# A change to a kernel

A Trainium2 kernel in raw Bass. Each change is traced through the code before it is run; then its result is given, and at the end why.

## The inputs

From the reference program:

~~~python
kernel_name = 'mk_pixart_seq_d1_seqx_r4_8f379d'
~~~

The reference program's inputs, by name, type and shape:

~~~text
x: float32 [8, 512, 256]
cond_1024: float32 [8, 256]
ctx_1024: float32 [8, 64, 256]
L0_xcond_ln_gamma: float32 [256]
L0_xcond_ln_beta: float32 [256]
L0_xcond_Wq: float32 [256, 256]
L0_xcond_Wk: float32 [256, 256]
L0_xcond_Wv: float32 [256, 256]
L0_xcond_router_W: float32 [768, 3]
L0_xcond_router_b: float32 [3]
L0_xcond_e_w1: float32 [3, 768, 512]
L0_xcond_e_b1: float32 [3, 512]
L0_xcond_e_w2: float32 [3, 512, 256]
L0_xcond_e_b2: float32 [3, 256]
L0_xcond_gate_w1: float32 [768, 256]
L0_xcond_gate_b1: float32 [256]
L0_xcond_gate_w2: float32 [256, 256]
L0_xcond_gate_b2: float32 [256]
L0_xcond_out_w: float32 [256, 256]
L0_xcond_out_b: float32 [256]
~~~

## The kernel

This version passes the check below. Parts that the changes do not touch are left out, as marked.

~~~python
from contextlib import ExitStack
import concourse.bass as bass
from concourse import mybir
F32 = mybir.dt.float32
F32R = mybir.dt.float32r
ALU = mybir.AluOpType
ACT = mybir.ActivationFunctionType
AX_X = mybir.AxisListType.X
PART = 128
LN_EPS = 1e-05
SPLIT_PASSES = ((0, 0), (0, 1), (1, 0))
HI, LO = 0, 1
def build(nc, x, cond, ctx, ln_gamma, ln_beta, Wq, Wk, Wv, router_W, router_b,
          e_w1, e_b1, e_w2, e_b2, gate_w1, gate_b1, gate_w2, gate_b2, out_w, out_b, out):
    B, T, H = x.shape
    NP = ctx.shape[1]
    E, _, R = e_w1.shape
    KC = H // PART
    NT = T // PART
    GB = H // PART
    EB = R // PART
    NB = GB + E * EB
    NCOL = NB * PART
    RP = 4
    TURN0 = 2
    NPAIR = B // 2
    assert 2 * NP == PART and B * NP == 512 and T == 512 and KC == 2
    FIRST = [0] + [GB + EB * e for e in range(E)]
    COUNT = [GB] + [EB] * E
    COLS = [slice(f * PART, (f + n) * PART) for f, n in zip(FIRST, COUNT)]
    NG = 1 + E
    GROUP_OF = [g for g in range(NG) for _ in range(COUNT[g])]
    STATS_SLOT = 7
    QUADS = 4
    QROWS = PART // QUADS
    assert QUADS * KC * QROWS == H
    LAG = 2
    SLOTS = B * NB
    EARLY = 2
    es = ExitStack()
    with es:
        def sb(name, shape, dt=F32):
            return es.enter_context(nc.sbuf_tensor(name, shape, dt))
        def sem(name):
            return es.enter_context(nc.semaphore(name))
        xn = sb("xn", [PART, NT, H])
        NJ = T // QROWS
        xq = sb("xq", [PART, NJ, H // QUADS])
        quad = sb("quad", [PART, NJ, H // QUADS])
        xhat0 = quad[:, :, :].rearrange("p j c -> p (j c)").rearrange("p (t h) -> p t h", t=NT)
        quad_blocks = quad[:, :, :].rearrange("p j (k a) -> p k j a", k=KC)
        xq_blocks = xq[:, :, :].rearrange("p j (k a) -> p k j a", k=KC)
        w1n = sb("w1n", [PART, 2, KC, NCOL], F32R)
        VCOL = RP + NCOL
        VCOLS = [slice(RP + c.start if g else 0, RP + c.stop) for g, c in enumerate(COLS)]
        vw_pair = sb("vw_pair", [PART, 2, VCOL], F32R)
        vw = sb("vw", [PART, 2, VCOL], F32R)
        w2 = sb("w2", [PART, 2, E * EB, H], F32R)
        gw2 = sb("gw2", [PART, 2, GB, H], F32R)
        SC = NP + RP
        qkr = sb("qkr", [PART, 2, KC, B, SC], F32R)
        HRING = 3
        h = sb("h", [PART, HRING, 2, T], F32R)
        warm = h[:, HRING - 1, LO, 0:2 * PART]
        hf = sb("hf", [PART, 2, T])
        nx = sb("nx", [PART, 2, 2, KC, T], F32R)
        nxf = sb("nxf", [PART, KC, T])
        nxf_blocks = nxf[:, :, :].rearrange("p k (j b) -> p k j b", b=QROWS)
        sm_d = sb("sm_d", [PART, NT, SC])
        sm_e = sb("sm_e", [PART, NT, SC])
        wcat = sb("wcat", [PART, NT, 2, NP], F32R)
        wT = sb("wT", [PART, 2, T], F32R)
        b2o = sb("b2o", [PART, KC, E])
        gb2_half = sb("gb2_half", [PART, KC])
# ... lines 75 to 81 stand in the diff
        router_rows = hf[0:RK, 0, PART:PART + E * PART]
        gw2_raw = hf[:, 1, :].rearrange("p (k n) -> p k n", k=GB)
        cols = sb("cols", [PART, NROWS])
        C_B1, C_GAMMA, C_BETA = 0, NB, NB + KC
        C_B2 = C_BETA + KC
        C_COND = C_B2 + E * KC
        C_GB2 = C_COND + B * KC
        C_OUTB = C_GB2 + KC
        zb = sb("zb", [PART, NB, B])
        wr = sb("wr", [PART, 3 * KC, RP])
        rb_bc = sb("rb_bc", [8, E])
        lb = sb("lb", [8, RP])
        lb_diag = sb("lb_diag", [8, B, RP])
        lb_bc = sb("lb_bc", [PART, B, RP])
        stats = sb("stats", [PART, NT, 6])
        mv = sb("mv", [PART, NT, 2])
        ve = sb("ve", [PART, NT])
        rstd = sb("rstd", [PART, NT])
        minus_half = sb("minus_half", [PART, NT])
        red = sb("red", [PART, 3, NT])
        red3 = sb("red3", [PART, 4, NT])
        lgn = sb("lgn", [PART, NT, RP])
        lg = sb("lg", [PART, NT, RP])
        lgd = sb("lgd", [PART, NT, RP])
        lge = sb("lge", [PART, NT, RP])
        ph = sb("ph", [PART, QROWS])
        phT = sb("phT", [PART, QROWS])
        ph_et = ph[:, 0:E * NT].rearrange("p (e t) -> p t e", t=NT)
        xhat_dram = nc.dram_tensor("xhat_dram", [T, H], F32, kind="Internal").ap()
        prob_dram = nc.dram_tensor("prob_dram", [E, T], F32, kind="Internal").ap()
        raw = ExitStack()
        w1v = raw.enter_context(nc.sbuf_tensor("w1v", [PART, KC, VCOL], F32))
        vT = raw.enter_context(nc.sbuf_tensor("vT", [PART, KC, B * NP], F32))
        STAGES = 3
        stage = raw.enter_context(nc.sbuf_tensor("stage", [PART, STAGES, KC, 512], F32))
# ... lines 117 to 128 left out
        p_bc = [work[:, 3072:3584], p_bc12[:, 0, :], p_bc12[:, 1, :]]
# ... lines 130 to 137 left out
        vT_lo = sb("vT_lo", [PART, KC, B * NP], F32R)
# ... lines 139 to 145 left out
        vT_hi = work_hi[:, KC * VGATE:KC * VGATE + KC * (B * NP - PART)] \
            .rearrange("p (k n) -> p k n", k=KC)
        VSPLITS = ("w1v1", "w1v2", "w1v3", "w1v0", "vT")
        VSPLIT = {n: i + 1 for i, n in enumerate(VSPLITS)}
        bank = [es.enter_context(nc.psum_tensor(f"bank{i}", [PART, 512], F32)) for i in range(8)]
# ... lines 151 to 154 left out
        ZB, AB, MB = (0, 1, 2), (3, 4, 5), (6, 7)
        s_x = sem("s_x")
        s_xhw, s_xhr, s_turn, s_xq = (sem(n) for n in ("s_xhw", "s_xhr", "s_turn", "s_xq"))
        s_pw, s_pbc, s_phc = sem("s_pw"), sem("s_pbc"), sem("s_phc")
        s_rows, s_ctx, s_wk, s_wq, s_wv = (sem(n) for n in ("s_rows", "s_ctx", "s_wk", "s_wq", "s_wv"))
        s_wr, s_ow, s_owq, s_gw2 = (sem(n) for n in ("s_wr", "s_ow", "s_owq", "s_gw2"))
        s_w1v = [sem(f"s_w1v{c}") for c in range(NG)]
        s_stage = [sem(f"s_stage{i}") for i in range(STAGES)]
        s_dup = [sem(f"s_dup{c}") for c in range(NG)]
        s_out = sem("s_out")
        s_pool0 = sem("s_pool0")
        s_prep = sem("s_prep")
        s_warm = sem("s_warm")
        s_pv = sem("s_pv")
        s_pa = sem("s_pa")
        s_w1hi, s_w1lo = sem("s_w1hi"), sem("s_w1lo")
        s_gwhi, s_gwlo = sem("s_gwhi"), sem("s_gwlo")
        s_zbc = sem("s_zbc")
        s_zb = sem("s_zb")
        s_b2p, s_b2o = sem("s_b2p"), sem("s_b2o")
        s_vwp, s_phi, s_plo = sem("s_vwp"), sem("s_phi"), sem("s_plo")
        s_vhi, s_vlo = sem("s_vhi"), sem("s_vlo")
        s_ewT, s_ewc = sem("s_ewT"), sem("s_ewc")
        s_fold, s_fhi, s_flo = sem("s_fold"), sem("s_fhi"), sem("s_flo")
        s_ve, s_rstd, s_xhat = sem("s_ve"), sem("s_rstd"), sem("s_xhat")
# ... lines 180 to 185 stand in the diff
        s_h = sem("s_h")
        s_hlo = sem("s_hlo")
        s_w2 = sem("s_w2")
        s_acc = sem("s_acc")
        s_comb = sem("s_comb")
        s_tg = sem("s_tg")
        s_gate, s_tgp, s_pair, s_base = (sem(n) for n in ("s_gate", "s_tgp", "s_pair", "s_base"))
        s_y, s_yq, s_xb = sem("s_y"), sem("s_yq"), sem("s_xb")
        s_o = sem("s_o")
        s_vc = sem("s_vc")
        blk = es.enter_context(nc.Block())
        staged = [("n", 0), ("c", 0), ("n", 1), ("c", 1), ("w2", 0), ("n", 2), ("c", 2), ("w2", 1),
                  ("n", 3), ("c", 3), ("w2", 2)]
        assert NG == 4
        def stage_of(kind, g):
            u = staged.index((kind, g))
            transfers = sum(QUADS if k == "n" else 1 for k, _ in staged[u % STAGES:u + 1:STAGES])
            return u % STAGES, (s_stage[u % STAGES], 16 * transfers)
        FIRST_PLAN = {2: ["vwp2", "ewT0", "split2"], 3: ["fold0"], 4: ["zb2"], 5: ["ewT1"],
                      6: ["xT", "split3"], 7: ["fold1"], 8: ["vwp3", "zb3", "vsplit1"], 9: ["ewT2", "vsplit2"], 10: ["sc"],
                      11: ["fold2", "vsplit3"], 12: ["wt", "vsplit0"], 13: ["lg"]}
        SECOND_PLAN = {0: ["vsplit4"], 3: ["nx", "vwp0"], 4: ["vwp1"], 5: ["sc"], 7: ["vwp2"], 8: ["wt"], 10: ["lg"],
                       11: ["vwp3"]}
        EVEN_PLAN = {1: ["nx"], 5: ["sc"], 8: ["wt"], 10: ["lg"]}
        ODD_PLAN = {1: ["nx"],2: ["vwp0"],3: ["vwp1"],  5: ["sc"],  7: ["vwp2"],8: ["wt"], 10: ["lg"], 11: ["vwp3"]}
        def plan(engine, b, j, when):
            nxt = b + 1
            at = FIRST_PLAN if b == 0 else SECOND_PLAN if b == 1 else ODD_PLAN if b % 2 == 1 else EVEN_PLAN
            steps = []
            for now in at.get(j, ()) if nxt < B else ():
                name = now.rstrip("0123456789")
                n = int(now[len(name):] or 0)
                args, pre, post = {
                    "xT": ((nxt,), {"act": ["nx_hi"], "dve": ["nx_full", "nx_lo"]}, {}),
                    "nx": ((nxt,), {"act": ["nx_hi"], "dve": ["nx_lo"]}, {}),
                    "sc": ((nxt,), {"act": ["cross", "exp"], "dve": ["score_max"]}, {"dve": ["weights"]}),
                    "wt": ((nxt,), {"act": ["wT_copy"]}, {}),
                    "lg": ((nxt,), {"act": ["exp_router"], "dve": ["router_max"]}, {"dve": ["router_prob"]}),
                    "vwp": (((b + 1) // 2, n), {"act": ["pair_hi"], "dve": ["pair_lo"]}, {}),
                    "ewT": ((n,), {"act": ["ew_copy"]}, {}),
                    "fold": ((n,), {"act": ["fold_hi"], "dve": ["fold_lo"]}, {}),
                    "zb": ((n,), {"dve": ["z_bias"]}, {}),
                    "split": ((n,), {}, {"act": ["w1_hi"], "dve": ["w1_lo"]}),
                    "vsplit": ((n,), {}, {"act": ["v_hi"], "dve": ["v_lo"]}),
                }[name]
                if engine == "pe":
                    steps += [(name, *args)] if when == "pre" and "split" not in name and name != "nx" else []
                else:
# ... lines 234 to 239 stand in the diff
                if b == 0 and j in (1, 2):
                    steps.append(("stats" if j == 1 else "normalise", 1))
                if b >= 1 and j == 3:
                    steps.append(("y_turn", b - 1))
                if b + 2 < B and j in (STATS_SLOT, STATS_SLOT + 2):
                    steps.append(("stats" if j == STATS_SLOT else "normalise", b + 2))
                if 1 <= b < B - 2 and j == NB - 1:
                    steps.append(("x_turn", b + 2))
                if b == 1 and j == 2:
                    steps.append(("x_turn", 2))
            return steps
        def run_plan(steps, engine, b, j, when):
            for name, *args in plan(engine, b, j, when):
                steps[name](*args)
        PREP = {n: i + 1 for i, n in enumerate(
            ("wkT", "wqT", "gT", "pT0", "pT1", "qk0", "cols", "qk1", "lb", "vT0", "lb_bc", "vT1"))}
        PV = {n: i + 1 for i, n in enumerate(("wkT", "pT0", "cols", "qk0", "lb", "qk1", "lb_bc"))}
        PA = {n: i + 1 for i, n in enumerate(("wqT", "gT", "pT1", "qk0", "qk1", "vT0", "vT1"))}
        def score_parts(half):
            return bank[MB[half]][:, 0:4 * SC].rearrange("p (t a n) -> p t a n", t=2, a=2)
        def quad_rows(v):
            return v.rearrange("(q k a) -> k q a", k=KC, a=QROWS)
        def quad_cols(m):
            return m.rearrange("p (q k a) -> p k q a", k=KC, a=QROWS)
        small = {"gate_b1": (C_B1, gate_b1.rearrange("(r c) -> r c", c=PART)),
# ... lines 265 to 277 left out
        def load_rows(eng, name):
            first, src = small[name]
            dst = rows[first:first + src.shape[0], :]
# ... lines 281 to 283 left out
        def quad_view(tokens, q):
            cols = slice(q * (H // QUADS), (q + 1) * (H // QUADS))
            return tokens.rearrange("(j b) h -> b j h", b=QROWS)[:, :, cols]
        def half_tokens(m):
            return slice(m * NJ // KC, (m + 1) * NJ // KC)
# ... lines 289 to 291 left out
        def _(sp):
# ... lines 293 to 317 left out
            def store_p(b):
# ... lines 319 to 322 left out
                for q in range(QUADS):
                    part = slice(q * QROWS, (q + 1) * QROWS)
                    sp.dma_start(rows_et[:, part], phT[q * QROWS:q * QROWS + E * NT, :]).then_inc(s_pw, 16)
            def load_p(b):
# ... lines 327 to 332 left out
                sp.dma_start(p_bc12[:, :, :].rearrange("p e t -> p (e t)"),
                             prob_dram[1:E].rearrange("e t -> (e t)").partition_broadcast(PART)).then_inc(s_pbc, 16)
            def first_layer(g, part):
                w = gate_w1 if g == 0 else e_w1[g - 1]
                return w[part * H:(part + 1) * H, :]
            def square(w):
                return w.rearrange("(k p) n -> p k n", p=PART)
            def load_w1v(g):
                sp.dma_start(w1v[:, :, RP + COLS[g].start:RP + COLS[g].stop], square(first_layer(g, 1))).then_inc(s_w1v[g], 16)
# ... lines 342 to 365 left out
            def load_vw(b, g):
                sp.wait_ge(s_plo, NG * (b // 2) + g + 1)
                sp.wait_ge(s_phi, NG * (b // 2) + g + 1)
                if b >= 1:
                    sp.wait_ge(s_z, NB * (b - 1) + FIRST[g] + COUNT[g])
                r = NP * (b % 2)
                for half in range(2):
                    sp.dma_start(vw[NP * half:NP * (half + 1), :, VCOLS[g]].bitcast(F32),
                                 vw_pair[r:r + NP, :, VCOLS[g]].bitcast(F32)).then_inc(s_dup[g], 16)
# ... lines 375 to 439 left out
        def _(pe):
            readers = {}
            def take(i, last_reader=None):
                if i in readers:
                    pe.wait_ge(*readers[i])
                readers[i] = last_reader
                return bank[i]
            def split_product(dst, pairs, first=True, last=True):
                n = len(pairs) * len(SPLIT_PASSES)
                i = 0
                for lhs, rhs in pairs:
                    for a, c in SPLIT_PASSES:
                        mm = pe.matmul(dst, lhs(a), rhs(c), start=first and i == 0, stop=last and i == n - 1)
                        i += 1
                return mm
            def x_transpose(b):
                pe.wait_ge(s_xhat, b + 1)
                for k in range(KC):
                    dst = take(MB[k], (s_nf, KC * b + k + 1))
                    for t in range(NT):
                        mm = pe.transpose(dst[:, t * PART:(t + 1) * PART], xhat0[:, t, k * PART:(k + 1) * PART],
                                          ident[:, :])
                mm.then_inc(s_xT, 1)
            def nx_lhs(b, k, t):
                return lambda part: nx[:, b % 2, part, k, t * PART:(t + 1) * PART]
            def scores(b):
                pe.wait_ge(s_nlo, KC * (b + 1))
                pe.wait_ge(s_nhi, KC * (b + 1))
                for t in range(NT):
                    if t % 2 == 0:
                        dst = take(MB[t // 2], (s_s, 2 * b + t // 2 + 1))
                    o = dst[:, (t % 2) * 2 * SC:(t % 2 + 1) * 2 * SC]
                    for k in range(KC):
                        pe.matmul(o, nx_lhs(b, k, t)(HI), qkr[:, :, k, b, :], start=k == 0, stop=False,
                                  skip_group_check=True)
                        mm = pe.matmul(o[:, 0:SC], nx_lhs(b, k, t)(LO), qkr[:, HI, k, b, :], start=False,
                                       stop=k == KC - 1, skip_group_check=True)
                mm.then_inc(s_sc, 1)
            def w_transpose(b):
# ... lines 479 to 481 left out
                dst = take(MB[1], (s_wT, b + 1))
                for t in range(NT):
                    mm = pe.transpose(dst[:, t * PART:(t + 1) * PART].bitcast(F32R),
                                      wcat[:, t, :, :].rearrange("p a n -> p (a n)"), ident_r[:, :])
                mm.then_inc(s_wt, 1)
            def logits(b):
                pe.wait_ge(s_wT, b + 1)
                pe.wait_ge(s_dup[0], 32 * (b + 1))
                dst = take(MB[1], (s_lgin, b + 1))
                for t in range(NT):
                    mm = pe.matmul(dst[:, 2 * t * RP:2 * (t + 1) * RP], wT[:, b % 2, t * PART:(t + 1) * PART],
                                   vw[:, :, 0:RP], start=True, stop=True)
                mm.then_inc(s_lg, 1)
            def pair_product(pair, g):
                pe.wait_ge(s_w1v[g], 16)
                done = (s_plo, NG * pair + g + 1)
                dst = take((PAIR_BANK if pair else FIRST_PAIR_BANK)[g], done)
# ... lines 499 to 501 left out
                if pair == 0:
                    for k in range(KC):
                        mm = pe.matmul(dst[:, 0:n], vT[:, k, 0:PART], w1v[:, k, VCOLS[g]],
                                       start=k == 0, stop=k == KC - 1)
                else:
# ... lines 507 to 510 left out
                    first = (pair - 1) * PART
                    v = (vT_hi[:, :, first:first + PART], vT_lo[:, :, PART + first:2 * PART + first])
                    w = (w1v_hi[g], w1v_lo[:, :, VCOLS[g]])
                    mm = split_product(dst[:, 0:n], [(lambda part, k=k: v[part][:, k, :],
                                                      lambda part, k=k: w[part][:, k, :]) for k in range(KC)])
                mm.then_inc(s_vwp, 1)
            def w2_transpose(e):
# ... lines 518 to 520 left out
                for k in range(KC):
                    dst = take(MB[k], (s_ewc, KC * e + k + 1))
                    for i in range(EB):
                        mm = pe.transpose(dst[:, i * PART:(i + 1) * PART], raw[:, i, k * PART:(k + 1) * PART],
                                          ident[:, :])
                mm.then_inc(s_ewT, 1)
            def w2_fold(e):
                pe.wait_ge(s_ewc, KC * (e + 1))
                pe.wait_ge(s_owq, KC)
                for i in range(EB):
                    if i % 2 == 0:
                        dst = take(MB[i // 2], (s_flo, 2 * e + i // 2 + 1))
                    for k in range(KC):
                        mm = pe.matmul(dst[:, (i % 2) * H:(i % 2 + 1) * H], ewT[:, k, i * PART:(i + 1) * PART],
                                       ow_raw[:, k, :], start=k == 0, stop=k == KC - 1)
                    if i % 2 == 1:
                        mm.then_inc(s_fold, 1)
            def anchor_product(g):
                i, arrived = stage_of("c", g)
                pe.wait_ge(*arrived)
                dst = take(ZBIAS_BANK[g], (s_zb, g + 1))
                for c in range(COUNT[g]):
                    for k in range(KC):
                        mm = pe.matmul(dst[:, c * B:(c + 1) * B], stage[:, i, k, c * PART:(c + 1) * PART],
                                       cols[:, C_COND + k:C_COND + B * KC:KC], start=k == 0, stop=k == KC - 1)
                mm.then_inc(s_zbc, 1)
            def b2_product():
                pe.wait_ge(s_owq, KC)
                pe.wait_ge(s_pv, PV["cols"])
                dst = take(B2_BANK, (s_b2o, 1))
                for m in range(KC):
                    for k in range(KC):
                        mm = pe.matmul(dst[:, m * E:(m + 1) * E], ow_raw[:, k, m * PART:(m + 1) * PART],
                                       cols[:, C_B2 + k:C_B2 + E * KC:KC], start=k == 0, stop=k == KC - 1)
                mm.then_inc(s_b2p, 1)
            steps = {"xT": x_transpose, "sc": scores, "wt": w_transpose, "lg": logits, "vwp": pair_product,
                     "ewT": w2_transpose, "fold": w2_fold, "zb": anchor_product}
            done = 0
            def prep(name, mm):
                nonlocal done
                done += 1
                assert PREP[name] == done
                mm.then_inc(s_prep, 1)
            def product(name, i, reader, lhs, rhs, n=B * NP, m=PART):
                dst = take(i, reader)
                for k in range(KC):
                    mm = pe.matmul(dst[0:m, 0:n], lhs(k), rhs(k), start=k == 0, stop=k == KC - 1)
                prep(name, mm)
            def turn(name, i, reader, raw):
                dst = take(i, reader)
                for j in range(KC):
                    for k in range(KC):
                        mm = pe.transpose(dst[:, j * H + k * PART:j * H + (k + 1) * PART],
                                          raw[:, k, j * PART:(j + 1) * PART], ident[:, :])
                prep(name, mm)
            def keep_busy(n):
                for _ in range(n):
                    pe.matmul(bank[7][:, 0:2 * PART], warm[:, 0:PART], warm, start=True, stop=True)
# ... lines 579 to 582 left out
            turn("wkT", 0, (s_pv, PV["wkT"]), wk_raw)
# ... lines 584 to 586 left out
            pe.wait_ge(s_pv, PV["wkT"])
            pe.wait_ge(s_pa, PA["wqT"])
            dst = take(4, (s_pa, PA["gT"]))
            for j in range(KC):
                for k in range(KC):
                    mm = pe.matmul(dst[:, j * H:(j + 1) * H], wkT[:, k, j * PART:(j + 1) * PART], wqT[:, k, :],
                                   start=k == 0, stop=k == KC - 1)
            prep("gT", mm)
            pe.wait_ge(s_ctx, 16)
            for k in range(KC):
                dst = take(2 + k, (s_pv, PV["pT0"]) if k == 0 else (s_pa, PA["pT1"]))
                for t in range(4):
                    mm = pe.transpose(dst[:, t * PART:(t + 1) * PART], ctx_raw[:, t, k * PART:(k + 1) * PART],
                                      ident[:, :])
                prep(f"pT{k}", mm)
            keep_busy(4)
            def keys(i):
                product(f"qk{i}", i, (s_pv, PV[f"qk{i}"]),
                        lambda j: gT[:, j, i * PART:(i + 1) * PART], lambda j: pT[:, j, :])
            def values(j):
                product(f"vT{j}", 2 + j, (s_pa, PA[f"vT{j}"]), lambda k: wv_raw[:, k, j * PART:(j + 1) * PART],
                        lambda k: pT[:, k, :])
            pe.wait_ge(s_pa, PA["gT"])
            pe.wait_ge(s_pv, PV["pT0"])
            pe.wait_ge(s_pa, PA["pT1"])
            keys(0)
            pe.wait_ge(s_rows, 16 * ROW_LOADS)
            dst = take(5, (s_pv, PV["cols"]))
            pe.transpose(dst[:, 0:NROWS], rows, ident[0:NROWS, 0:NROWS])
            for e in range(E):
                mm = pe.transpose(dst[:, NROWS + e * RK:NROWS + (e + 1) * RK], router_rows[:, e:E * PART:E],
                                  ident[0:RK, 0:RK])
            prep("cols", mm)
            keys(1)
            x_transpose(0)
            pe.wait_ge(s_pv, PV["cols"])
            product("lb", 5, (s_pv, PV["lb"]), lambda k: cols[:, C_COND + k:C_COND + B * KC:KC],
                    lambda k: wr[:, 2 * KC + k, :], n=RP, m=B)
# ... lines 625 to 631 stand in the diff
            pe.wait_ge(s_pool0, 7)
            scores(0)
            anchor_product(0)
            pe.wait_ge(s_pa, PA["vT1"])
            pair_product(0, 0)
            pair_product(0, 1)
            def first_layer_nx(s):
                b, j = divmod(s, NB)
                g = GROUP_OF[j]
                if b == 0 and j == FIRST[g]:
                    pe.wait_ge(s_w1hi, g + 1)
                    pe.wait_ge(s_w1lo, g + 1)
                if j == 0:
                    pe.wait_ge(s_nlo, KC * (b + 1))
# ... lines 646 to 653 stand in the diff
                if j == 0:
                    pe.wait_ge(s_wT, b + 1)
                if j == FIRST[g]:
                    pe.wait_ge(s_dup[g], 32 * (b + 1))
                for part in (HI, LO):
                    mm = pe.matmul(bank[ZB[s % 3]][:, :], vw[:, part, RP + j * PART:RP + (j + 1) * PART],
                                   wT[:, b % 2, :], start=False, stop=part == LO)
                mm.then_inc(s_z, 1)
            def second_layer(s):
                b, j = divmod(s, NB)
                g = GROUP_OF[j]
                c = j - FIRST[g]
                pe.wait_ge(s_hlo, s + 1)
                if b == 0 and g == 0 and c == 0:
                    pe.wait_ge(s_gwhi, GB)
                    pe.wait_ge(s_gwlo, GB)
                if b == 0 and g > 0 and c % 2 == 0:
                    pe.wait_ge(s_flo, 2 * (g - 1) + c // 2 + 1)
                    pe.wait_ge(s_fhi, 2 * (g - 1) + c // 2 + 1)
                for m in range(KC):
                    u = 2 * (NG * b + g) + m
                    if c == 0:
                        take(AB[u % 3], (s_tg, 2 * b + m + 1) if g == 0 else (s_comb, 2 * (E * b + g - 1) + m + 1))
                    o = bank[AB[u % 3]][:, :]
                    half = slice(m * PART, (m + 1) * PART)
                    for i, (w, a) in enumerate(SPLIT_PASSES):
                        lhs = gw2[:, w, c, half] if g == 0 else w2[:, w, j - GB, half]
                        mm = pe.matmul(o, lhs, h[:, s % HRING, a, :], start=c == 0 and i == 0,
                                       stop=c == COUNT[g] - 1 and i == 2)
                    if m == 0 and c == COUNT[g] - 1:
                        mm.then_inc(s_acc, 1)
                if c == COUNT[g] - 1:
                    mm.then_inc(s_acc, 1)
                else:
                    mm.then_inc(s_w2, 1)
            first_layer_nx(0)
            w_transpose(0)
            first_layer_nx(1)
            anchor_product(1)
            b2_product()
            logits(0)
            for s in range(SLOTS + LAG):
                b, j = divmod(s, NB)
                if s < SLOTS:
# ... lines 698 to 706 stand in the diff
        def h_free(eng, s):
            b, j = divmod(s, NB)
            g = GROUP_OF[j]
            if j == FIRST[g] + COUNT[g] - 1:
                eng.wait_ge(s_acc, 2 * (NG * b + g + 1))
            else:
                eng.wait_ge(s_w2, s + 1 - (NG * b + g))
        @blk.scalar
        def _(act):
            for name in small:
                load_rows(act, name)
            load_router(act)
            def nx_hi(b):
                for k in range(KC):
                    act.wait_ge(s_nf, KC * b + k + 1)
                    if b >= 2 and k == 0:
                        act.wait_ge(s_z, NB * (b - 1))
                    act.copy(nx[:, b % 2, HI, k, :], nxf[:, k, :]).then_inc(s_nhi, 1)
            def cross(b):
                act.wait_ge(s_sc, b + 1)
                if b >= 1:
                    act.wait_ge(s_wc, b)
                for half in range(2):
                    act.copy(sm_e[:, 2 * half:2 * half + 2, :], score_parts(half)[:, :, 1, :]).then_inc(s_cross, 1)
            def exp(b):
                act.wait_ge(s_d, b + 1)
                act.activation(sm_e[:, :, 0:NP], sm_d[:, :, 0:NP], ACT.Exp, scale=H ** -0.5).then_inc(s_e, 1)
            def wT_copy(b):
                act.wait_ge(s_wt, b + 1)
# ... lines 736 to 741 stand in the diff
            def pair_hi(pair, g):
                act.wait_ge(s_vwp, NG * pair + g + 1)
                if pair >= 1:
                    act.wait_ge(s_dup[g], 32 * 2 * pair)
                src = bank[(PAIR_BANK if pair else FIRST_PAIR_BANK)[g]]
                act.copy(vw_pair[:, HI, VCOLS[g]], src[:, 0:VCOLS[g].stop - VCOLS[g].start]).then_inc(s_phi, 1)
            def ew_copy(e):
                act.wait_ge(s_ewT, e + 1)
                if e >= 1:
                    act.wait_ge(s_fold, 2 * e)
                for k in range(KC):
                    act.copy(ewT[:, k, :], bank[MB[k]][:, :]).then_inc(s_ewc, 1)
            def fold_hi(e):
                for i in range(2):
                    act.wait_ge(s_fold, 2 * e + i + 1)
                    act.copy(w2[:, HI, e * EB + 2 * i:e * EB + 2 * i + 2, :].rearrange("p i h -> p (i h)"),
                             bank[MB[i]][:, :]).then_inc(s_fhi, 1)
            def gate_tanh(b):
                if b == 0:
                    act.wait_ge(s_b2o, 1)
                else:
                    act.wait_ge(s_base, KC * b)
                for m in range(KC):
                    u = 2 * NG * b + m
                    act.wait_ge(s_acc, u + 1)
                    act.activation(tg[:, m, :], bank[AB[u % 3]][:, :], ACT.Tanh, scale=0.5,
                                   bias=gb2_half[:, m:m + 1]).then_inc(s_tg, 1)
            def gate_factor(b):
                for m in range(KC):
                    act.wait_ge(s_tg, KC * b + m + 1)
                    act.activation(tg[:, m, :], tg[:, m, :], ACT.Copy, bias=1.0).then_inc(s_gate, 1)
            def w1_hi(g):
                i, arrived = stage_of("n", g)
                act.wait_ge(*arrived)
                act.copy(w1n[:, HI, :, COLS[g]], stage[:, i, :, 0:COUNT[g] * PART]).then_inc(s_w1hi, 1)
            def v_hi(n):
                if n == NG:
                    act.copy(vT_hi, vT[:, :, PART:]).then_inc(s_vhi, 1)
                    return
                if n == 0:
                    act.wait_ge(s_fold, 2 * E)
                else:
# ... lines 784 to 790 stand in the diff
                act.wait_ge(s_prep, PREP[name])
                act.copy(dst, bank[i][:, :]).then_inc(s_pa, 1)
            def keys_hi(i):
                act.wait_ge(s_prep, PREP[f"qk{i}"])
                act.copy(qkr[:, HI, i, :, 0:NP], bank[i][:, :].rearrange("p (b n) -> p b n", b=B)).then_inc(s_pa, 1)
            prep("wqT", wqT.rearrange("p k n -> p (k n)"), 1)
            act.wait_ge(s_prep, PREP["gT"])
            for j in range(KC):
                ins = act.copy(gT[:, j, :].rearrange("p (k q a) -> p k q a", k=KC, a=QROWS),
                               quad_cols(bank[4][:, j * H:(j + 1) * H]))
            ins.then_inc(s_pa, 1)
            prep("pT1", pT[:, 1, :], 3)
            keys_hi(0)
            keys_hi(1)
            nx_hi(0)
            prep("vT0", vT[:, 0, :], 2)
            w1_hi(0)
            prep("vT1", vT[:, 1, :], 3)
            cross(0)
            pair_hi(0, 0)
            exp(0)
            pair_hi(0, 1)
            w1_hi(1)
            wT_copy(0)
            act.wait_ge(s_gw2, 16)
            for k in range(GB):
                act.copy(gw2[:, HI, k, :].rearrange("p (m q a) -> p m q a", m=KC, a=QROWS), quad_cols(gw2_raw[:, k, :]))\
                   .then_inc(s_gwhi, 1)
            exp_router(0)
            for s in range(SLOTS):
                b, j = divmod(s, NB)
                run_plan(steps, "act", b, j, "pre")
                if b == 0 and j == FIRST[GROUP_OF[j]]:
                    act.wait_ge(s_zb, GROUP_OF[j] + 1)
                if s == 1:
                    act.wait_ge(s_gwlo, GB)
                act.wait_ge(s_z, s + 1)
                if s >= 2:
                    act.wait_ge(s_hlo, s - 1)
                z = bank[ZB[s % 3]][:, :]
                act.activation(hf[:, s % 2, :], z, ACT.Silu, bias=zb[:, j, b:b + 1]).then_inc(s_h, 1)
                if s >= HRING:
                    h_free(act, s - HRING)
                act.activation(h[:, s % HRING, HI, :], z, ACT.Silu, bias=zb[:, j, b:b + 1]).then_inc(s_h, 1)
                run_plan(steps, "act", b, j, "post")
# ... lines 836 to 841 left out
        def _(dve):
# ... lines 843 to 873 left out
            def nx_full(b):
# ... lines 875 to 878 left out
                for k in range(KC):
                    affine(b, k, bank[MB[k]][:, :])
# ... lines 881 to 891 left out
            def nx_lo(b):
                if b >= 2:
                    dve.wait_ge(s_z, NB * (b - 1))
                for k in range(KC):
                    dve.wait_ge(s_nhi, KC * b + k + 1)
                    dve.tensor_tensor(nx[:, b % 2, LO, k, :], nxf[:, k, :],
                                      nx[:, b % 2, HI, k, :].bitcast(F32), ALU.subtract).then_inc(s_nlo, 1)
            def over_last(v, n):
                return v.unsqueeze(2).broadcast_to([PART, NT, n])
            def score_max(b):
# ... lines 902 to 904 left out
                for half in range(2):
                    dve.wait_ge(s_cross, 2 * b + half + 1)
                    tiles = slice(2 * half, 2 * half + 2)
                    dve.tensor_tensor(sm_d[:, tiles, :], score_parts(half)[:, :, 0, :], sm_e[:, tiles, :],
                                      ALU.add).then_inc(s_s, 1)
                dve.wait_ge(s_s, 2 * b + 2)
                s = sm_d[:, :, 0:NP]
                dve.tensor_reduce(red[:, 0, :], s, AX_X, ALU.max).then_inc(s_max, 1)
                bias = lb_bc[:, b, :].unsqueeze(1).broadcast_to([PART, NT, RP])
                if b >= 1:
                    dve.wait_ge(s_lgin, b)
                dve.tensor_tensor(lgn[:, :, :], sm_d[:, :, NP:SC], bias, ALU.add).then_inc(s_lgn, 1)
                dve.wait_ge(s_max, b + 1)
                dve.tensor_tensor(s, s, over_last(red[:, 0, :], NP), ALU.subtract).then_inc(s_d, 1)
            def weights(b):
                dve.wait_ge(s_e, b + 1)
                link(dve.tensor_reduce(red[:, 1, :], sm_e[:, :, 0:NP], AX_X, ALU.add))
                link(dve.reciprocal(red[:, 2, :], red[:, 1, :]))
                link(dve.tensor_tensor(sm_d[:, :, 0:NP], sm_e[:, :, 0:NP], over_last(red[:, 2, :], NP), ALU.mult))
                if b >= 1:
                    dve.wait_ge(s_wt, b)
                link(dve.tensor_copy(wcat[:, :, HI, :], sm_d[:, :, 0:NP]))
                dve.tensor_tensor(wcat[:, :, LO, :], sm_d[:, :, 0:NP], wcat[:, :, HI, :].bitcast(F32),
                                  ALU.subtract).then_inc(s_wc, 1)
            def router_max(b):
                dve.wait_ge(s_lg, b + 1)
                dve.wait_ge(s_lgn, b + 1)
                src = bank[MB[1]][:, 0:NT * 2 * RP].rearrange("p (t a c) -> p t a c", t=NT, a=2)
                link(dve.tensor_tensor(lgn[:, :, :], src[:, :, LO, :], lgn[:, :, :], ALU.add))
                dve.tensor_tensor(lg[:, :, :], src[:, :, HI, :], lgn[:, :, :], ALU.add).then_inc(s_lgin, 1)
# ... lines 935 to 950 left out
            def pair_lo(pair, g):
                dve.wait_ge(s_phi, NG * pair + g + 1)
                src = bank[(PAIR_BANK if pair else FIRST_PAIR_BANK)[g]]
                dve.tensor_tensor(vw_pair[:, LO, VCOLS[g]], src[:, 0:VCOLS[g].stop - VCOLS[g].start],
                                  vw_pair[:, HI, VCOLS[g]].bitcast(F32), ALU.subtract).then_inc(s_plo, 1)
            def fold_lo(e):
                for i in range(2):
                    dve.wait_ge(s_fhi, 2 * e + i + 1)
                    blocks = slice(e * EB + 2 * i, e * EB + 2 * i + 2)
                    dve.tensor_tensor(w2[:, LO, blocks, :].rearrange("p i h -> p (i h)"), bank[MB[i]][:, :],
                                      w2[:, HI, blocks, :].rearrange("p i h -> p (i h)").bitcast(F32),
                                      ALU.subtract).then_inc(s_flo, 1)
            def w1_lo(g):
                i, _ = stage_of("n", g)
                dve.wait_ge(s_w1hi, g + 1)
                dve.tensor_tensor(w1n[:, LO, :, COLS[g]], stage[:, i, :, 0:COUNT[g] * PART],
                                  w1n[:, HI, :, COLS[g]].bitcast(F32), ALU.subtract).then_inc(s_w1lo, 1)
            def z_bias(g):
                blocks = slice(FIRST[g], FIRST[g] + COUNT[g])
                dve.wait_ge(s_zbc, g + 1)
                dve.tensor_tensor(zb[:, blocks, :],
                                  bank[ZBIAS_BANK[g]][:, 0:COUNT[g] * B].rearrange("p (j b) -> p j b", b=B),
                                  cols[:, C_B1 + FIRST[g]:C_B1 + FIRST[g] + COUNT[g]].unsqueeze(2)
                                  .broadcast_to([PART, COUNT[g], B]), ALU.add).then_inc(s_zb, 1)
            def b2_out():
                dve.tensor_scalar(gb2_half[:, :], cols[:, C_GB2:C_GB2 + KC], 0.5, None, ALU.mult)
                dve.wait_ge(s_b2p, 1)
                dve.tensor_tensor(b2o[:, :, :], bank[B2_BANK][:, 0:KC * E].rearrange("p (m e) -> p m e", e=E),
# ... lines 979 to 981 left out
                name = "vT" if n == NG else f"w1v{n}"
                dve.wait_ge(s_vhi, VSPLIT[name])
                if n == NG:
                    src, lo, hi = vT[:, :, PART:], vT_lo[:, :, PART:], vT_hi
                else:
                    dve.wait_ge(s_vwp, n + 1)
                    src, lo, hi = w1v[:, :, VCOLS[n]], w1v_lo[:, :, VCOLS[n]], w1v_hi[n]
                dve.tensor_tensor(lo, src, hi.bitcast(F32), ALU.subtract).then_inc(s_vlo, 1)
            steps = {"v_lo": v_lo, "stats": stats_of, "normalise": normalise, "nx_full": nx_full, "x_turn": x_turn, "y_turn": y_turn,
                     "nx_lo": nx_lo,
                     "score_max": score_max, "weights": weights, "router_max": router_max,
                     "router_prob": router_prob, "pair_lo": pair_lo, "fold_lo": fold_lo, "w1_lo": w1_lo,
                     "z_bias": z_bias}
            done = 0
            def prep(name, ins):
                nonlocal done
                done += 1
                assert PV[name] == done
                ins.then_inc(s_pv, 1)
            def prep_copy(name, dst, i, n=512):
                dve.wait_ge(s_prep, PREP[name])
                prep(name, dve.tensor_copy(dst, bank[i][:, 0:n]))
            def keys_lo(i):
                dve.wait_ge(s_pa, PA[f"qk{i}"])
                src = bank[i][:, :].rearrange("p (b n) -> p b n", b=B)
# ... lines 1007 to 1013 stand in the diff
            prep_copy("pT0", pT[:, 0, :], 2)
            stats_of(0)
            dve.wait_ge(s_prep, PREP["cols"])
            dve.wait_ge(s_pool0, 3)
            dve.tensor_copy(cols[:, :], bank[5][:, 0:NROWS])
            prep("cols", dve.tensor_copy(wr[:, :, 0:E],
                                         bank[5][:, NROWS:NROWS + E * RK].rearrange("p (e k) -> p k e", k=RK)))
            normalise(0)
            keys_lo(0)
            dve.wait_ge(s_pv, PV["cols"])
            nx_full(0)
            dve.wait_ge(s_wr, 16)
            dve.wait_ge(s_prep, PREP["lb"])
            link(dve.tensor_tensor(lb[:, 0:E], bank[5][0:8, 0:E], rb_bc[:, :], ALU.add))
            dve.wait_ge(s_pool0, 2)
            prep("lb", dve.tensor_tensor(lb_diag[:, :, :], ident[0:8, 0:B].unsqueeze(2).broadcast_to([8, B, RP]),
                                         lb[:, :].unsqueeze(1).broadcast_to([8, B, RP]), ALU.mult))
            keys_lo(1)
            nx_lo(0)
            prep_copy("lb_bc", lb_bc[:, :, :].rearrange("p b c -> p (b c)"), 5, B * RP)
            w1_lo(0)
            dve.wait_ge(s_pv, PV["lb_bc"])
            score_max(0)
            pair_lo(0, 0)
            weights(0)
# ... lines 1039 to 1044 left out
            for k in range(GB):
                dve.wait_ge(s_gwhi, k + 1)
                hi, lo = (gw2[:, part, k, :].rearrange("p (m q a) -> p m q a", m=KC, a=QROWS) for part in (HI, LO))
                dve.tensor_tensor(lo, quad_cols(gw2_raw[:, k, :]), hi.bitcast(F32), ALU.subtract).then_inc(s_gwlo, 1)
            router_prob(0)
            def expert(b, g, m, dst, weight):
                u = 2 * (NG * b + g) + m
                dve.wait_ge(s_acc, u + 1)
                dve.scalar_tensor_tensor(dst[:, m, :], bank[AB[u % 3]][:, :], b2o[:, m, g - 1:g], weight,
# ... lines 1054 to 1093 left out
            for s in range(SLOTS + LAG):
                b, j = divmod(s, NB)
                if s < SLOTS:
                    run_plan(steps, "dve", b, j, "pre")
                    dve.wait_ge(s_h, 2 * (s + 1))
                    if s >= HRING:
                        h_free(dve, s - HRING)
                    dve.tensor_tensor(h[:, s % HRING, LO, :], hf[:, s % 2, :],
                                      h[:, s % HRING, HI, :].bitcast(F32), ALU.subtract).then_inc(s_hlo, 1)
                if s >= LAG:
                    b2, j2 = divmod(s - LAG, NB)
                    g = GROUP_OF[j2]
                    if j2 == FIRST[g] + COUNT[g] - 1:
# ... lines 1107 to 1121 left out
                if s < SLOTS:
                    run_plan(steps, "dve", b, j, "post")
        @blk.gpsimd
        def _(pool):
# ... lines 1126 to 1159 left out
            pool.wait_ge(s_pv, PV["cols"])
            pool.tensor_copy(w1v[:, :, 0:RP], wr[:, KC:2 * KC, :]).then_inc(s_pool0, 1)
            wr_nx = wr[:, 0:KC, :].unsqueeze(2).broadcast_to([PART, KC, B, RP])
            pool.tensor_copy(qkr[:, HI, :, :, NP:SC], wr_nx).then_inc(s_pool0, 1)
            pool.wait_ge(s_pool0, 6)
            pool.tensor_tensor(qkr[:, LO, :, :, NP:SC], wr_nx, qkr[:, HI, :, :, NP:SC].bitcast(F32),
                               ALU.subtract).then_inc(s_pool0, 1)
            pool.wait_ge(s_pv, PV["lb_bc"])
# ... lines 1168 to 1186 left out
def kernel(**inputs):
# ... lines 1188 to 1193 left out
    for name in _INS:
        a = _np.ascontiguousarray(inputs[name])
        arrays[f"in_{name}_dram"] = a
        args.append(nc.dram_tensor(f"in_{name}_dram", a.shape, _mybir.dt.from_np(a.dtype), kind="ExternalInput").ap())
    shape = tuple(inputs["x"].shape)
    args.append(nc.dram_tensor("out_0_dram", shape, _mybir.dt.float32, kind="ExternalOutput").ap())
# ... lines 1200 to 1202 left out
~~~

## The check

Each version is built for the chip and then run in the instruction-level simulator with its race detector on. The run must end, and the outputs must be finite and agree with the reference within bounds. A version can fail by a data race, a semaphore race, a deadlock, NaN or inf, wrong values, a read of memory that it has not written, or a refusal by the build. The simulator fills memory that was never written with NaN and refuses most reads of bytes that still belong to an earlier tile.

## Change 1, to the kernel above

~~~diff
--- before.py
+++ after.py
@@ -75,7 +75,8 @@
         p_bc12 = sb("p_bc12", [PART, E - 1, T])
         ident = sb("ident", [PART, PART])
         ident_r = sb("ident_r", [PART, PART], F32R)
-        ones8 = sb("ones8", [8, PART])
+        w_low = sb("w_low", [PART, T], F32R)
+        ones8 = p_bc12[0:8, 0, 0:PART]
         NROWS = NB + 4 * KC + E * KC + B * KC
         rows = hf[0:NROWS, 0, 0:PART]
         RK = 3 * KC
@@ -180,6 +181,7 @@
         s_xT, s_nf, s_nhi, s_nlo = sem("s_xT"), sem("s_nf"), sem("s_nhi"), sem("s_nlo")
         s_sc, s_d, s_e, s_wc, s_wt, s_wT = (sem(n) for n in ("s_sc", "s_d", "s_e", "s_wc", "s_wt", "s_wT"))
         s_lg, s_lgin, s_d3, s_e3, s_ph = (sem(n) for n in ("s_lg", "s_lgin", "s_d3", "s_e3", "s_ph"))
+        s_wlow = sem("s_wlow")
         s_cross, s_s = sem("s_cross"), sem("s_s")
         s_max, s_lgn = sem("s_max"), sem("s_lgn")
         s_z = sem("s_z")
@@ -234,6 +236,8 @@
                     steps += [(f, *args) for f in (pre if when == "pre" else post).get(engine, [])]
             if when == "post" and engine == "act" and j == GB + LAG - 1:
                 steps.append(("gate_tanh", b))
+            if when == "pre" and engine == "act" and j == NB - 1 and nxt < B:
+                steps.append(("lower_weights", nxt))
             if when == "post" and engine == "act" and j == GB + LAG:
                 steps.append(("gate_factor", b))
             if when == "post" and engine == "dve":
@@ -625,7 +629,7 @@
             pe.wait_ge(s_wv, 16)
             values(0)
             pe.wait_ge(s_pv, PV["lb"])
-            prep("lb_bc", pe.matmul(take(5, (s_pv, PV["lb_bc"]))[:, 0:B * RP], ones8[:, :],
+            prep("lb_bc", pe.matmul(take(5, (s_pv, PV["lb_bc"]))[:, 0:B * RP], ones8,
                                     lb_diag[:, :, :].rearrange("p b c -> p (b c)"), start=True, stop=True))
             values(1)
             pe.wait_ge(s_pv, PV["qk1"])
@@ -646,8 +650,31 @@
                     pe.wait_ge(s_nhi, KC * (b + 1))
                 dst = (bank[ZB[s % 3]] if s >= 3 else take(ZB[s % 3]))[:, :]
                 block = slice(j * PART, (j + 1) * PART)
-                split_product(dst, [(lambda part, k=k: w1n[:, part, k, block],
-                                     lambda part, k=k: nx[:, b % 2, part, k, :]) for k in range(KC)], last=False)
+                mm = split_product(dst, [(lambda part, k=k: w1n[:, part, k, block],
+                                          lambda part, k=k: nx[:, b % 2, part, k, :]) for k in range(KC)],
+                                   first=b == 0, last=b >= 1)
+                if b >= 1:
+                    mm.then_inc(s_z, 1)
+            def evidence_pair(s):
+                b, j = divmod(s, NB)
+                if j == 0:
+                    pe.wait_ge(s_wT, b + 1)
+                    pe.wait_ge(s_wlow, 16 * b)
+                if j == FIRST[GROUP_OF[j]]:
+                    pe.wait_ge(s_dup[GROUP_OF[j]], 32 * (b + 1))
+                pe.wait_ge(s_h, 2 * (s - 1))
+                rows = slice(0, NP), slice(NP, PART)
+                def part_product(i, half, part, moving, start=False):
+                    block = slice(RP + (j + i) * PART, RP + (j + i + 1) * PART)
+                    pe.matmul(bank[ZB[(s + i) % 3]][:, :], vw[rows[half], part, block], moving[rows[half], :],
+                              start=start, stop=False, skip_group_check=True)
+                w = wT[:, b % 2, :]
+                part_product(0, 0, HI, w, start=True)
+                part_product(1, 1, LO, w_low, start=True)
+                part_product(0, 0, LO, w)
+                part_product(1, 1, HI, w)
+                part_product(1, 0, HI, w)
+                part_product(0, 1, HI, w)
             def first_layer_evidence(s):
                 b, j = divmod(s, NB)
                 g = GROUP_OF[j]
@@ -698,9 +725,11 @@
                     if s == 0:
                         first_layer_evidence(s)
                     run_plan(steps, "pe", b, j, "pre")
+                    if b >= 1 and j % 2 == 0:
+                        evidence_pair(s)
                     if s >= EARLY:
                         first_layer_nx(s)
-                    if s > 0:
+                    if b == 0 and s > 0:
                         first_layer_evidence(s)
                 if s >= LAG:
                     second_layer(s - LAG)
@@ -736,6 +765,10 @@
                 if b >= 2:
                     act.wait_ge(s_z, NB * (b - 1))
                 act.copy(wT[:, b % 2, :], bank[MB[1]][:, :]).then_inc(s_wT, 1)
+            def lower_weights(b):
+                act.wait_ge(s_wT, b + 1)
+                act.wait_ge(s_z, NB * b - 1)
+                act.dma_start(w_low[NP:PART, :].bitcast(F32), wT[0:NP, b % 2, :].bitcast(F32)).then_inc(s_wlow, 16)
             def exp_router(b):
                 act.wait_ge(s_d3, b + 1)
                 act.activation(lge[:, :, 0:E], lgd[:, :, 0:E], ACT.Exp).then_inc(s_e3, 1)
@@ -784,7 +817,7 @@
                     act.wait_ge(*{("n", 3): (s_w1lo, NG), ("c", 3): (s_zbc, NG), ("w2", 2): (s_ewT, E)}[
                         [p for i, p in enumerate(staged) if i % STAGES == HI_STAGE[n]][-1]])
                 act.copy(w1v_hi[n], w1v[:, :, VCOLS[n]]).then_inc(s_vhi, 1)
-            steps = {"v_hi": v_hi, "nx_hi": nx_hi, "cross": cross, "exp": exp, "wT_copy": wT_copy, "exp_router": exp_router,
+            steps = {"lower_weights": lower_weights, "v_hi": v_hi, "nx_hi": nx_hi, "cross": cross, "exp": exp, "wT_copy": wT_copy, "exp_router": exp_router,
                      "pair_hi": pair_hi, "ew_copy": ew_copy, "fold_hi": fold_hi, "gate_tanh": gate_tanh, "gate_factor": gate_factor,
                      "w1_hi": w1_hi}
             def prep(name, dst, i):
@@ -1007,7 +1040,7 @@
                 prep(f"qk{i}", dve.tensor_tensor(qkr[:, LO, i, :, 0:NP], src, qkr[:, HI, i, :, 0:NP].bitcast(F32),
                                                  ALU.subtract))
             dve.memset(warm.bitcast(F32), 0.0).then_inc(s_warm, 1)
-            dve.memset(ones8[:, :], 1.0)
+            dve.memset(ones8, 1.0)
             dve.memset(ph[:, :], 0.0)
             link(dve.memset(lb[:, :], 0.0))
             prep_copy("wkT", wkT.rearrange("p k n -> p (k n)"), 0)
~~~

### Trace

1. Hunks in order.
- New SBUF tensor `w_low` [128, 512] F32R; `ones8` becomes the view `p_bc12[0:8, 0, 0:PART]`.
- New semaphore `s_wlow`.
- `plan`: ACT step `lower_weights(nxt)` at slot j = NB-1, "pre".
- `lb_bc` matmul reads `ones8` without `[:, :]`.
- `first_layer_nx`: for b ≥ 1 no `start`, has `stop`, increments `s_z`. New `evidence_pair(s)` writes banks `ZB[s%3]` and `ZB[(s+1)%3]` from 64-partition slices of `vw`, `wT`, `w_low`.
- PE loop: `evidence_pair` at even j for b ≥ 1; `first_layer_evidence` only for b = 0.
- ACT `lower_weights`: DMA `wT[0:64, b%2]` to `w_low[64:128]`, `s_wlow` += 16; added to `steps`.
- DVE `memset(ones8, 1.0)`.

2. Constants. NP = 64, B = 8, T = 512, KC = 2, GB = 2, NG = 4, E = 3. `w2_fold` loops `i in range(EB)` with `MB[i // 2]` and `s_fold` counted as `2 * e`, so EB = 4 and NB = 14. FIRST = [0, 2, 6, 10]. All are even, so a pair (j, j+1) with j even lies in one group and one `s_dup[g]` wait covers both blocks.

3. Space. `w_low` adds 2048 bytes per partition, and `ones8` frees 512; net 1536. Several allocations lie in omitted lines, so the total cannot be formed.

4. The `ones8` alias. Is `p_bc12` overwritten before PE reads the ones? The memset comes first on DVE, PE waits `s_pv ≥ PV["lb"]` and then reads. The later writer is the `load_p` DMA into `p_bc12`, whose waits are left out. It loads probabilities that `store_p` takes from `phT`, downstream of `router_prob`, `score_max(0)` and `prep_copy("lb_bc")`, which waits on `s_prep` from that matmul. The data chain puts the DMA after the read, as far as printed lines go.

5. Arithmetic. `wcat[:, t]` is (HI, LO) × 64, so `wT` rows 0:64 hold w_hi and rows 64:128 hold w_lo. `load_vw` puts the same 64 rows in both halves of `vw`.
- Block j: (0,0,HI) hi·w_hi, (0,0,LO) lo·w_hi, (0,1,HI) hi·w_lo.
- Block j+1: (1,1,LO, `w_low`) lo·w_hi, (1,1,HI) hi·w_lo, (1,0,HI) hi·w_hi.
Only lo·lo is dropped, the same term that `SPLIT_PASSES` drops. Each bank's first matmul has `start=True` over 512 columns and 128 partitions, and later ones accumulate. The values agree if ordering holds.

6. `w_low` bytes. Only `moving[rows[1], :]` = partitions 64:128 is read, exactly the DMA's destination. PE waits `s_wlow ≥ 16 * b`; batch 1 needs 16, from `lower_weights(1)` at s = 13; batch 7 needs 112, the seventh DMA. Can the next DMA overwrite early? `act.wait_ge(s_z, NB * b - 1)` for b = 2 needs 27, given by `first_layer_nx(26)`, issued after `evidence_pair(26)`, the last reader in batch 1. The Trainium skill page "PSUM — Partial Sum Buffer" states that matmuls start and complete in program order, so that read is done. DMA n+1 thus follows PE's wait on DMA n, and only one is in flight: no ambiguous count.

7. Deadlock? At s = 13 ACT waits `s_wT ≥ 2` (its own `wT_copy` at j = 12 in `FIRST_PLAN`) and `s_z ≥ 13`, already awaited in slot 12. `s_z` still gets one increment per slot: `first_layer_evidence` for s = 0..13, `first_layer_nx` from 14 on. `evidence_pair(14)` waits `s_h ≥ 26`, the second Silu of slot 12, which needs `h_free(9)`, from `second_layer(9)` issued at s = 11. No cycle appears.

8. Bank reuse against ACT. `evidence_pair(14)` writes `ZB[2]` (last used by slot 11) and `ZB[0]` (slot 12). ACT increments `s_h` twice per slot, so 2·(14−1) = 26 covers slots 0..12. At s = 110: 218 covers slots to 108; the banks belong to slots 107 and 108. `first_layer_nx(15)` writes bank 0 after that wait. ACT reads slot 14's bank 2 while PE writes bank 0: different banks. This suspicion closes on `pe.wait_ge(s_h, 2 * (s - 1))`.

9. `wT` source read by the DMA. Writer `wT_copy(b)` is covered by `s_wT`. The next write to that half is `wT_copy(b+2)`, behind `s_z ≥ NB*(b+1)`, which follows PE's `s_wlow` wait for b. `load_vw` waits `s_z ≥ NB*(b-1)+FIRST+COUNT`, given by the last block's `first_layer_nx`, after the pair reading `vw`. Both are ordered.

10. Row tiles. Each `part_product` has K = 64 with both operands at partition 0 or 64. The Trainium skill page "TensorE: Matmul & The Clock Gate" says the operands' start partition sets the row tile and that matmuls in distinct row groups run concurrently. With bank X = `ZB[s%3]` and Y = `ZB[(s+1)%3]`, the order is:
1: X, rows 0. 2: Y, rows 64. 3: X, rows 0. 4: Y, rows 64. 5: Y, rows 0. 6: X, rows 64.
Pairs 1-2, 2-3, 3-4 and 5-6 differ in bank. Is 4-5 safe? `part_product(1, 1, HI, w)` and `part_product(1, 0, HI, w)` are adjacent, both write all 512 columns and all four quadrants of Y, from different row tiles, with no semaphore between them. Matmul 4 holds rows 64:128 only; rows 0:64 are free once 3 has streamed, and 3 started just before 4. Matmul 5 can therefore start while 4 is still writing Y. In-order start and end does not exclude overlap.

11. Consequence. The Trainium skill page "PSUM — Partial Sum Buffer" states that different row tiles must not access one bank at the same time, that software must synchronise them, and that such writes raise the collision error. No `then_inc` or `wait_ge` stands inside the six calls. Matmuls 3 and 6 (bank X, rows 0 and 64) are likewise unsynchronised, though 5 sits between on rows 0:64. First occurrence: s = 14, bank 0, matmuls 4 and 5. With equal lengths 3-4 and 5-6 may run nearly in lockstep, so the real overlap may be short, but nothing printed orders 4's end before 5's start.

12. Remaining legality. The DMA is SBUF to SBUF, F32 on both sides through `bitcast`, so no cast is asked of the ACT queue. `w_low` is F32R like `wT`. Operands of each matmul share a start partition. The nx matmuls continue a group whose start was issued with `skip_group_check=True`; how the builder treats that is not printed.

13. Weighing. Semaphore counts, bank reuse, `w_low`, and the arithmetic all close. The one open fault is the unordered pair of row-tile writes into bank Y in every `evidence_pair`, met first at s = 14. It is a PSUM bank conflict. A space refusal cannot be assessed. The forecast is a data race on PSUM, with a pass possible if queue order is accepted for these matmuls.

Verdict before the run: it fails with a data race (chance of passing: 42 in 100).

### Result

The version failed with a data race.

~~~text
PsumBankConflict: PSUM bank conflict (core 0): PE WRITE(bank0) and the earlier PE WRITE(bank0) both use PSUM bank 0, partitions 0-31, and nothing orders them: the earlier instruction is PE instruction #395 and engine PE is only synchronized with PE instructions through #377. PSUM collision: two Tensor Engine matmuls from different row tiles (stationary operands at SBUF partitions 64 and 0, tiling mode 64x128) write the same PSUM bank quadrant (partitions 0-127 and 0-127) without ordering. The PE array runs different row tiles of one tiling mode concurrently; on trn2 this is NRT error 1004 (PSUM_COLLISION) at 4 or more fp32 columns per matmul and silently wrong sums at 1-2 columns.
Prior Instruction I-1019 :  PE Matmult out=[dt.float32@bank0_set:[[512, 128], [1, 512]]] in=[dt.float32r@wT_set+66048:[[1024, 64], [1, 512]], dt.float32r@vw_set+230020:[[3592, 64], [1, 128]]] start_tensor_calc=False stop_tensor_calc=False tile_size=(64, 128) tile_position=(64, 0) 
Current Instruction I-1020 :  PE Matmult out=[dt.float32@bank0_set:[[512, 128], [1, 512]]] in=[dt.float32r@wT_set+512:[[1024, 64], [1, 512]], dt.float32r@vw_set+132:[[3592, 64], [1, 128]]] start_tensor_calc=False stop_tensor_calc=False tile_size=(64, 128) tile_position=(0, 0) 
~~~

## Trying a fix

Steps 10 and 11 found it: I-1019 is matmul 4, position (64, 0); I-1020 is matmul 5, (0, 0); both write bank0, and PE is synchronized only through #377, not #395. One completion wait between them must cover 3 before 6 too.

~~~diff
--- before.py
+++ after.py
@@ -183,4 +183,5 @@
         s_lg, s_lgin, s_d3, s_e3, s_ph = (sem(n) for n in ("s_lg", "s_lgin", "s_d3", "s_e3", "s_ph"))
         s_wlow = sem("s_wlow")
+        s_tile = sem("s_tile")
         s_cross, s_s = sem("s_cross"), sem("s_s")
         s_max, s_lgn = sem("s_max"), sem("s_lgn")
@@ -667,11 +668,12 @@
                 def part_product(i, half, part, moving, start=False):
                     block = slice(RP + (j + i) * PART, RP + (j + i + 1) * PART)
-                    pe.matmul(bank[ZB[(s + i) % 3]][:, :], vw[rows[half], part, block], moving[rows[half], :],
-                              start=start, stop=False, skip_group_check=True)
+                    return pe.matmul(bank[ZB[(s + i) % 3]][:, :], vw[rows[half], part, block], moving[rows[half], :],
+                                     start=start, stop=False, skip_group_check=True)
                 w = wT[:, b % 2, :]
                 part_product(0, 0, HI, w, start=True)
                 part_product(1, 1, LO, w_low, start=True)
                 part_product(0, 0, LO, w)
-                part_product(1, 1, HI, w)
+                part_product(1, 1, HI, w).then_inc(s_tile, 1)
+                pe.wait_ge(s_tile, (s - NB) // 2 + 1)
                 part_product(1, 0, HI, w)
                 part_product(0, 1, HI, w)
~~~

The increment fires when matmul 4 completes, and 3 completes before it, so 5 and 6 each follow the other row tile's last write. The count is 1 at s = 14 and 49 at s = 110; PE waits only on its own earlier work, so no cycle arises. Remaining risks are whether the detector credits 3 through 4, and the group continued by the full-height nx matmuls, which the first failure preceded. Chance of passing: 80 in 100.

The patched version stopped with an error in the simulator.

~~~text
RuntimeError: I-1025: start=False matmul into bank2 outside an open accumulation group in that PSUM bank (none started, already stopped, or the data belongs to another group): missing start=True?
~~~

### A second try, on top of the first

The first fault is gone: no bank conflict is reported, and the run gets past the tile switch. A second fault that it hid now shows. The order in `s = 14` is `evidence_pair(14)`, then `first_layer_nx(14)`, whose bank is `ZB[14 % 3]` = bank2, as in the message; I-1025 is likely its first matmul. Change 1 gives that matmul `first=b == 0`, so `start=False`, under the group check. The group's start stands in `part_product`, issued with `skip_group_check=True`, which likely keeps it out of the group record, so none is open. This repair puts all nine matmuls of a block in one checked group: `start=True` first, `stop=True` on the last nx matmul. Dropping the flag in `part_product` does so for both banks; adding it to nx would only evade the check.

~~~diff
--- before.py
+++ after.py
@@ -669,5 +669,5 @@
                     block = slice(RP + (j + i) * PART, RP + (j + i + 1) * PART)
                     return pe.matmul(bank[ZB[(s + i) % 3]][:, :], vw[rows[half], part, block], moving[rows[half], :],
-                                     start=start, stop=False, skip_group_check=True)
+                                     start=start, stop=False)
                 w = wT[:, b % 2, :]
                 part_product(0, 0, HI, w, start=True)
~~~

Each bank gets one start over all 128 partitions and 512 columns, two more evidence matmuls, six nx matmuls, then a stop before ACT reads. Groups open in several banks at once already occur in batch 0. No count or byte changes. The main risk is that the check may refuse one group spanning 64-row and 128-row tiles; a fault in later slots could also show. Chance of passing: 76 in 100.

The patched version passed the check.

The pass confirms the completion wait and the single checked group per bank; the patched version was not run on a chip. The wait cures the row-tile fault. The second hunk changes no matmul, start flag or stop flag; it only lets the group check see the starts that were already there. Together they keep the six half-height products, `w_low` and the `ones8` alias. It gives up the overlap of matmul 4 with matmul 5. The wait was never run without the group edit to the end, so neither hunk is proven alone.

## Why change 1 failed

The deciding rule comes from the Trainium skill page "PSUM — Partial Sum Buffer": different row tiles must not write one bank at once, and software must synchronise them. Before the change, the evidence matmuls took all 128 rows, so no second row tile existed.

The second fault has its own rule: a matmul with `start=False` under the group check must continue a group that the simulator has on record for that bank. Before the change, `first_layer_nx` opened the group and `first_layer_evidence` closed it, both under the check. The change moved the start into matmuls that skip the check while the nx matmuls stayed under it. The pass after dropping the flag bears this out. This second fault lies in the simulator's record of groups: the start and accumulate flags were the same with and without it.

By that page, an overlap at 512 columns raises error 1004 on a chip; this kernel on a chip: not run.

The trace in hindsight. The forecast was right about the first fault. Steps 10 and 11 decided it. Step 13 counts only the pair in bank Y as open, where step 11 had also named matmuls 3 and 6; the one wait in the patched version orders both.

Step 12 left open how a group started with `skip_group_check=True` is treated. That was the second fault: the build accepted it, and the simulator refused the continuation once the first fault was gone. Step 13 did not carry the point forward, so it named one open fault where there were two.

Step 3 left the space total open, and the build settles it. Step 4 rested on left-out `load_p` waits. The result settles step 13's doubt: queue order is not accepted across row tiles of one tiling mode that write the same PSUM bank quadrant. The patched version keeps the `ones8` alias, `w_low` and the `s_h` wait, which supports steps 4, 6 and 8 in the simulator only.

To carry over. When a change splits a 128-row matmul into 64-row matmuls at partitions 0 and 64, list the bank and row tile of each one. Where two row tiles write one bank quadrant and could run at once, the later write must wait for the earlier one to complete, because PE program order alone does not keep them apart; one wait may serve several such pairs. Also check that a group which a matmul continues under the group check was started by a matmul under that check.
